# A change to a kernel

A Trainium2 kernel in raw Bass. Each change is traced through the code before it is run; then its result is given, and at the end why.

## The inputs

From the reference program:

~~~python
kernel_name = 'mk_macaron_d2_jaxref_r8_4ea749'
~~~

The reference program's inputs, by name, type and shape:

~~~text
L0_attn_x: float32 [8, 256, 128]
L0_attn_time_decay: float32 [128]
L0_attn_time_first: float32 [128]
L0_attn_W_tm: float32 [128, 384]
L0_attn_g1: float32 [128]
L0_attn_b1: float32 [128]
L0_attn_tmk: float32 [1, 1, 128]
L0_attn_tmv: float32 [1, 1, 128]
L0_attn_tmr: float32 [1, 1, 128]
L0_attn_W_cm: float32 [128, 512]
L0_attn_W_cp: float32 [512, 128]
L0_attn_g2: float32 [128]
L0_attn_b2: float32 [128]
L0_attn_cmk: float32 [1, 1, 128]
L0_attn_cmr: float32 [1, 1, 128]
L0_ffn_w_router: float32 [128, 8]
L0_ffn_fc1_w: float32 [8, 128, 256]
L0_ffn_fc2_w: float32 [8, 128, 128]
L0_ffn_gate_w: float32 [128, 256]
L0_ffn_up_w: float32 [128, 256]
L0_ffn_down_w: float32 [256, 128]
L1_attn_W_in: float32 [256, 128]
L1_attn_W_dt: float32 [16, 128]
L1_attn_b_dt: float32 [16]
L1_attn_W_B: float32 [1024, 128]
L1_attn_W_C: float32 [1024, 128]
L1_attn_W_out: float32 [128, 128]
L1_attn_A_log: float32 [16]
L1_ffn_w12: float32 [8, 256, 128]
L1_ffn_w3: float32 [8, 128, 128]
L1_ffn_shared_w1: float32 [512, 128]
L1_ffn_shared_w2: float32 [512, 128]
L1_ffn_shared_w3: float32 [128, 512]
L1_ffn_router_w: float32 [8, 128]
L1_ffn_expert_bias: float32 [8]
~~~

## The kernel

This version passes the check below. Parts that the changes do not touch are left out, as marked.

~~~python
from contextlib import ExitStack
import concourse.bass as bass
from concourse import mybir
ALU = mybir.AluOpType
ACT = mybir.ActivationFunctionType
AX = mybir.AxisListType
F32 = mybir.dt.float32
F32R = mybir.dt.float32r
BF16 = mybir.dt.bfloat16
U32 = mybir.dt.uint32
P = 128
BATCH, SEQ = 8, 256
TOKENS = BATCH * SEQ
TILES = TOKENS // P
BT = 4
BLK = BT * P
NBLK = TILES // BT
EXPERTS = 8
# ... lines 19 to 22 left out
        self.sem = sem
        self.base = 0
    def at(self, value):
        least = value if isinstance(value, int) else value.min_val
        assert least + self.base > 0
        return value + self.base
# ... lines 29 to 35 left out
class RawWeights:
    def __init__(self, sb, c, tag, jobs, extra=(), one_semaphore=True, raws=None):
        self.jobs, self.extra = jobs, extra
        self.raws = raws or [sb(f"{tag}_rawbuf{k}", [P] + list(j[0]), F32)[:] for k, j in enumerate(jobs)]
# ... lines 40 to 44 left out
    def load(self, sp, some=slice(None)):
        for (shape, parts, hi, lo), raw, (count, total) in list(zip(self.jobs, self.raws, self.arrived))[some]:
# ... lines 47 to 53 left out
def split_hi(nc, act, c, job):
    (shape, parts, hi, lo), raw, (count, total) = job
    act.wait_ge(count.sem, count.at(total))
    nc.scalar.copy(hi, raw).then_inc(c["raw_hi"].sem, 1)
# ... lines 58 to 61 left out
def three_pass(pe, out, weights, moving, start, stop):
    pe.matmul(out, weights[0], moving[0], start=start, stop=False)
    pe.matmul(out, weights[0], moving[1], start=False, stop=False)
    return pe.matmul(out, weights[1], moving[0], start=False, stop=stop)
class FfnKind:
    def __init__(self, weights, softmax, bias=None):
        self.w, self.softmax, self.bias = weights, softmax, bias
        self.units, self.shared = weights.units, weights.shared
def ffn_stream(nc, tag, counts, spare, sb, ps, x, xt, consts, kinds, gate_dram, norm, loads=(), splits=(), out_dram=None, entry=None, begun=False, heads=False, opening=None):
    splits = split_jobs(splits)
    OWN = len(opening[0].jobs) if opening else 0
    LEAD, BEHIND = 4, 2
    ROWS = 4
    RING = 5
    BLOCKS = NBLK * len(kinds)
# ... lines 77 to 88 stand in the diff
    c = counts
    credit = {"down": RING, "sil": 2, "p1": 2, "hhi": RING, "hlo": RING, "prod": 4, "acc_s": 1, "ot": 1, "out": 1, "gts": 1,
              "store": 1, "xt": 1, "lgs": 1}
    for name, k in credit.items():
# ... lines 93 to 95 left out
    def unit(n, u):
        S, U = kind(n).shared, kind(n).units
        if n < BLOCKS - 1:
# ... lines 99 to 108 left out
    def soft(n):
        return n < BLOCKS and kind(n).softmax
    def step(n, k):
# ... lines 112 to 114 left out
        return (n + 1, k - U) if n + 1 < BLOCKS else None
    def cols(n):
        return bass.ts(n % NBLK, BLK)
    def tile_of(n, j):
        return n % NBLK * BT + j
    with ExitStack() as ctx:
        def tile(name, shape, dt=F32):
            return ctx.enter_context(sb(f"{tag}_{name}", shape, dt))
        stats, moments, veps, rstd, xn = (norm[n] for n in ("stats", "moments", "veps", "rstd", "xn"))
        logits_t = tile("logits_t", [EXPERTS, BLK])
        key = tile("key", [P, BT, EXPERTS])
        th = tile("th", [P, BT, EXPERTS])
# ... lines 127 to 136 left out
        gate_row = tile("gate_row", [P, ROWS, BLK])
        sil = tile("sil", [P, 2, BLK])
        p1 = tile("p1", [P, 2, BLK])
        prod = tile("prod", [P, RING, BLK])
        hhi = tile("hhi", [P, RING, BLK], F32R)
        hlo = tile("hlo", [P, RING, BLK], F32R)
        acc_s = tile("acc_s", [P, BLK])
# ... lines 144 to 151 stand in the diff
        rank = consts["iota8"]
        def few(t):
            return t.unsqueeze(2).broadcast_to([P, BT, EXPERTS])
        def turned_logits():
            return ps_t[:, 0:BT * EXPERTS].rearrange("p (j e) -> p j e", j=BT)
        @block.tensor
        def _(pe):
# ... lines 159 to 181 left out
            def turn_x(n):
                pe.wait_ge(c["xn"].sem, c["xn"].at(n + 1))
                pe.wait_ge(c["gts"].sem, c["gts"].at(min(n, BLOCKS)))
                if n > BLOCKS:
                    pe.wait_ge(c["xlo"].sem, c["xlo"].at(n))
                for j in range(BT):
                    last = pe.transpose(ps_t[:, bass.ts(j, P)], xn[:, j], consts["ident"][:])
                last.then_inc(c["xt"].sem, 1)
            def route(n):
                xs = [xhi[:, cols(n)], xlo[:, cols(n)]]
                pe.wait_ge(c["xlo"].sem, c["xlo"].at(n + 1))
                pe.wait_ge(c["lgs"].sem, c["lgs"].at(n))
                three_pass(pe, ps_l[0:EXPERTS, :], [t[:] for t in kind(n).w.router], xs, True, True).then_inc(c["lg"].sem, 1)
            def turn_logits(n):
                pe.wait_ge(c["lgs"].sem, c["lgs"].at(n + 1))
                for j in range(BT):
                    last = pe.transpose(ps_t[:, bass.ts(j, EXPERTS)], logits_t[:, bass.ts(j, P)],
                                        consts["ident"][0:EXPERTS, 0:EXPERTS])
                last.then_inc(c["lgt"].sem, 1)
            def turn_gates(n):
# ... lines 202 to 207 stand in the diff
                for j in range(BT):
                    last = pe.transpose(ps_o[:, bass.ts(j, P)], acc_s[:, bass.ts(j, P)], consts["ident"][:])
                last.then_inc(c["ot"].sem, 1)
            def body(n):
                U = kind(n).units
                for p in range(U):
# ... lines 214 to 219 left out
                    if n + 1 < BLOCKS:
# ... lines 221 to 223 left out
                            turn_gates(n + 1)
                    if n + 2 < HEADED and p == (6 if soft(n + 1) else 7):
                        turn_x(n + 2)
                    if n + 2 < BLOCKS and p == U - 1:
# ... lines 228 to 233 stand in the diff
                pe.wait_ge(c["filled"].sem, c["filled"].at(4))
            if not begun:
                turn_x(0)
            split_up_to(2)
# ... lines 238 to 241 left out
            up(0, 2)
            turn_gates(0)
            turn_x(1)
            up(0, 3)
# ... lines 246 to 251 stand in the diff
            def gate(n, u):
                g = at_unit(n, u)
                act.wait_ge(c["a"].sem, c["a"].at(g + 1))
                act.wait_ge(c["p1"].sem, c["p1"].at(g - 1))
                nc.scalar.activation(sil[:, u % 2], ps_a[:, u % 2], ACT.Silu).then_inc(c["sil"].sem, 1)
            def high(n, u):
# ... lines 258 to 263 left out
                nc.scalar.copy(hhi[:, u % R], prod[:, u % R]).then_inc(c["hhi"].sem, 1)
            def high_x(n):
                act.wait_ge(c["xt"].sem, c["xt"].at(n + 1))
                nc.scalar.copy(xhi[:, cols(n)], ps_t[:]).then_inc(c["xhi"].sem, 1)
            def take_logits(n):
                act.wait_ge(c["lg"].sem, c["lg"].at(n + 1))
                nc.scalar.copy(logits_t[:], ps_l[0:EXPERTS, :]).then_inc(c["lgs"].sem, 1)
            def tanh(n):
                if kind(n).softmax:
                    act.wait_ge(c["gap"].sem, c["gap"].at(n + 1))
                    nc.scalar.activation(gth[:], gap[:], ACT.Tanh, scale=0.5).then_inc(c["gth"].sem, 1)
                else:
                    act.wait_ge(c["lgt"].sem, c["lgt"].at(n + 1))
                    nc.scalar.activation(th[:], turned_logits(), ACT.Tanh, scale=0.5).then_inc(c["gth"].sem, 1)
            def take_gates(n):
                act.wait_ge(c["gt"].sem, c["gt"].at(n + 1))
                act.wait_ge(c["store"].sem, c["store"].at(n))
                nc.scalar.copy(gates_t[:], ps_t[0:EXPERTS * BT, 0:P]).then_inc(c["gts"].sem, 1)
            def take_out(n):
                act.wait_ge(c["down"].sem, c["down"].at(at_unit(n, kind(n).units)))
                act.wait_ge(c["ot"].sem, c["ot"].at(n))
                nc.scalar.copy(acc_s[:], ps_acc[:]).then_inc(c["acc_s"].sem, 1)
            def body(n):
                U = kind(n).units
                for p in range(U):
# ... lines 289 to 293 left out
                    if n + 1 < BLOCKS:
# ... lines 295 to 301 left out
                        high_x(n + 2)
                    if heads and (n, p) == (BLOCKS - 1, 10):
                        high_x(BLOCKS + 2)
                    for k in SPLITS.get((n, p), ()) if splits else ():
# ... lines 306 to 311 stand in the diff
                last = apply_norm(nc, x, entry, m, which)
                if which:
                    last.then_inc(c["r_tok"].sem, 1)
            def own(k):
# ... lines 316 to 334 left out
            for n in range(BLOCKS):
                body(n)
        @block.vector
        def _(dve):
# ... lines 339 to 355 left out
            def measure(n):
                if n >= NBLK:
                    dve.wait_ge(c["out"].sem, c["out"].at(n - NBLK + 1))
                for j in range(BT):
                    last = nc.vector.bn_stats(stats[:, j], x[:, tile_of(n, j)])
                last.then_inc(c["stats"].sem, 1)
                dve.wait_ge(c["stats"].sem, c["stats"].at(n + 1))
                for j in range(BT):
                    last = nc.vector.bn_aggr(moments[:, j], stats[:, j])
                last.then_inc(c["moments"].sem, 1)
# ... lines 366 to 403 left out
            def add_out(n):
                dve.wait_ge(c["ot"].sem, c["ot"].at(n + 1))
                xb = x[:, bass.ts(n % NBLK, BT)]
                nc.vector.scalar_tensor_tensor(out=xb, in0=ps_o[:].rearrange("p (j c) -> p j c", j=BT), scalar=0.5,
                                               in1=xb, op0=ALU.mult, op1=ALU.add).then_inc(c["out"].sem, 1)
            def body(n):
                U = kind(n).units
                for p in range(U):
# ... lines 412 to 418 left out
                    if n + 1 < BLOCKS and p == (1 if kind(n + 1).softmax else 2):
# ... lines 420 to 425 left out
                    if n + 3 < HEADED and p == U - 2:
                        measure(n + 3)
                    if heads and n == BLOCKS - 1:
                        if p == 5:
                            measure(BLOCKS + 2)
                        if p == 8:
                            normal(BLOCKS + 2)
                        if p == 10:
                            low_x(BLOCKS + 2)
                    if entry:
                        next_stage(n, p)
                    for k in DVE_SPLITS.get((n, p), ()) if splits else ():
                        split_lo(nc, dve, c, splits[k], k)
            def next_stats(m):
                take_stats(nc, x, entry, m).then_inc(c["r_st"].sem, 1)
                dve.wait_ge(c["r_st"].sem, c["r_st"].at(m + 1))
                take_moments(nc, entry, m).then_inc(c["r_mom"].sem, 1)
# ... lines 443 to 449 stand in the diff
                if opening:
                    split_lo(nc, dve, c, splits[k], k)
            def landed(k):
# ... lines 453 to 456 left out
            if not begun:
                landed(0)
                measure(0)
# ... lines 460 to 463 left out
                if not opening:
                    measure(1)
                low_x(0)
                if opening:
                    landed(1)
                    measure(1)
            own(3)
            normal(1)
            if not opening:
                measure(2)
# ... lines 474 to 476 left out
            if opening:
                landed(2)
                measure(2)
# ... lines 480 to 485 left out
            for n in range(BLOCKS):
                body(n)
            add_out(BLOCKS - 1)
        @block.gpsimd
        def _(pool):
# ... lines 491 to 498 left out
            def scale(n):
# ... lines 500 to 502 left out
                G.tensor_tensor(rstd[:], veps[:], consts["minus_half"][:, 0:BT], ALU.pow).then_inc(c["rstd"].sem, 1)
            def weights(n):
# ... lines 505 to 542 left out
            if opening:
                G.memset(consts["ident"][:], 0.0).then_inc(c["filled"].sem, 1)
                G.memset(consts["minus_half"][:], -0.5).then_inc(c["filled"].sem, 1)
# ... lines 546 to 563 left out
        def _(sp):
            def rows(n, between=None):
                part = n % NBLK
                sp.wait_ge(c["gts"].sem, c["gts"].at(n + 1))
                sp.dma_start(gate_dram[bass.ts(part, EXPERTS * BT)], gates_t[:]).then_inc(c["stored"].sem, 16)
                sp.wait_ge(c["stored"].sem, c["stored"].at(n * 16 + 16))
                sp.sem_inc(c["store"].sem, 1)
                for e in range(EXPERTS):
# ... lines 572 to 577 left out
                    sp.dma_start(gate_row[:, e % ROWS], source.broadcast_to([P, BLK])).then_inc(c[f"row{e % ROWS}"].sem, 16)
# ... lines 579 to 605 left out
    for n in range(BLOCKS):
# ... lines 607 to 625 left out
def take_stats(nc, x, entry, m):
    for j in range(m * BT, m * BT + BT):
        last = nc.vector.bn_stats(entry["stats"][:, j], x[:, j])
    return last
def take_moments(nc, entry, m):
    for j in range(m * BT, m * BT + BT):
        last = nc.vector.bn_aggr(entry["mom"][:, j], entry["stats"][:, j])
    return last
def scale_norms(nc, pool, c, consts, entry, m):
    G = nc.gpsimd
    some = slice(BT * m, BT * (m + 1))
    r, mean, var = entry["rs"][:, m], entry["mom"][:, some, 0], entry["mom"][:, some, 1]
# ... lines 638 to 642 left out
    G.tensor_tensor(r[:, 2:4].rearrange("p a b -> p (a b)"), r[:, 0:2].rearrange("p a b -> p (a b)"),
                    consts["minus_half"][:, 0:2 * BT], ALU.pow).then_inc(c["r_c1"].sem, 1)
    pool.wait_ge(c["r_c1"].sem, c["r_c1"].at(2 * m + 2))
    G.tensor_tensor(r[:, 5:7], r[:, 2:4], r[:, 4:5].broadcast_to([P, 2, BT]), ALU.mult).then_inc(c["r_rs"].sem, 1)
def apply_norm(nc, x, entry, m, which):
    dst, scale, bias = (("ytok", 2, 5), ("ztok", 3, 6))[which]
    for j in range(BT):
        r = entry["rs"][:, m]
# ... lines 651 to 656 stand in the diff
    for dst, src in (("omk", "tmk"), ("omv", "tmv"), ("omr", "tmr"), ("omck", "cmk"), ("omcr", "cmr")):
        last = V.tensor_scalar(v[dst], v[src], -1.0, 1.0, ALU.mult, ALU.add)
    last.then_inc(c["r_om"].sem, 1)
    V.tensor_tensor(v["nuwh"], v["u"], v["w"], ALU.add).then_inc(c["r_uw"].sem, 1)
    dve.wait_ge(c["r_uw"].sem, c["r_uw"].at(1))
    V.tensor_scalar(v["nuwh"], v["nuwh"], -0.5, None, ALU.mult).then_inc(c["r_vec"].sem, 1)
def prepare_mixing(nc, dve, c, v, consts, entry, w):
    V = nc.vector
    dve.wait_ge(c["r_om"].sem, c["r_om"].at(1))
    for q, om in enumerate(("omk", "omv", "omr")):
        V.tensor_scalar(entry["diag"][:, q], consts["ident"][:], v[om], None, ALU.mult)
    V.tensor_scalar(entry["half_ident"][:], consts["ident"][:], 0.5, None, ALU.mult)
    V.tensor_tensor(w["tm"][:], w["tm"][:], w["tmrow"][:], ALU.mult).then_inc(c["r_prep"].sem, 1)
def rwkv_phase(nc, counts, spare, sb, ps, x, xt, consts, w, v, entry, norm):
    LOW = -1e38
    NS = BLK // SEQ
    T1 = SEQ + 1
    GROWN = 4
    c = counts
    with ExitStack() as ctx:
        def one(name, shape, dt=F32):
            return ctx.enter_context(sb(f"rw_{name}", shape, dt))
        def tiles(name, shape, dt=F32):
            return [one(f"{name}{h}", shape, dt) for h in range(2)]
# ... lines 681 to 692 stand in the diff
        def seqs(t):
            return t.rearrange("p (b t) -> p b t", b=NS)
        def mid(buf):
            return buf[:, :, 1:T1]
        def prev(buf):
            return buf[:, :, 0:SEQ]
        def key_bank(m):
            return mixed[2 * (m % 2)]
        def val_bank(m):
            return mixed[2 * (m % 2) + 1]
        def gate_of(m):
            return ztok[m][:].rearrange("p j c -> p (j c)")
        def kk_bank(n):
            return grown[1 - n % 2]
        @block.tensor
        def _(pe):
            def turn_in(m):
                h = m % 2
                pe.wait_ge(c["r_tok"].sem, c["r_tok"].at(m + 1))
                if m >= 2:
                    pe.wait_ge(c["r_tok2"].sem, c["r_tok2"].at(m - 1))
                    pe.wait_ge(c["r_zf2"].sem, c["r_zf2"].at(m - 1))
                for src, bank in ((ytok, key_bank(m)), (ztok, val_bank(m))):
                    for j in range(BT):
                        last = pe.transpose(bank[:, bass.ts(j, P)], src[m][:, j], ident[:])
# ... lines 718 to 728 stand in the diff
            def mix_val(m):
                mix(m, 1, val_bank(m)).then_inc(c["r_v"].sem, 1)
            def mix_rec(m):
                if m:
                    pe.wait_ge(c["r_tr"].sem, c["r_tr"].at(m))
                mix(m, 2, mixed[4]).then_inc(c["r_r"].sem, 1)
            def turn_x2(m):
# ... lines 736 to 738 left out
                for j in range(BT):
                    b, s = j // 2, j % 2
                    last = pe.transpose(key_bank(m)[:, bass.ts(j, P)], x2[h][:, b, 1 + s * P:1 + (s + 1) * P], ident[:])
                last.then_inc(c["r_t2"].sem, 1)
            def turn_z2(m):
# ... lines 744 to 746 left out
                for j in range(BT):
                    last = pe.transpose(val_bank(m)[:, bass.ts(j, P)], ytok[m][:, j], ident[:])
# ... lines 749 to 755 left out
            def shrink(n):
# ... lines 757 to 760 left out
                pe.matmul(grown[2][:], w["cp"][:, j], sq[n % 2][:], start=j == 0, stop=j == GROWN - 1).then_inc(c["r_vv"].sem, 1)
            def turn_out(m):
                h = m % 2
                pe.wait_ge(c["r_gate"].sem, c["r_gate"].at(m + 1))
                for j in range(BT):
                    b, s = j // 2, j % 2
                    part = grown[2][:, bass.ts(j, P)]
                    pe.matmul(part, x2[h][:, b, 1 + s * P:1 + (s + 1) * P], ident[:], start=True, stop=False)
                    last = pe.matmul(part, tg[h][:, bass.ts(j, P)], half_ident[:], start=False, stop=True)
                last.then_inc(c["r_ot"].sem, 1)
            def head_turn(m):
                pe.wait_ge(c["xn"].sem, c["xn"].at(m + 1))
                pe.wait_ge(c["r_tr"].sem, c["r_tr"].at(NBLK))
# ... lines 774 to 784 stand in the diff
            turn_x2(0)
            turn_z2(0)
            turn_x2(1)
            turn_in(2)
            grow(0)
            grow(1)
            mix_key(2)
# ... lines 792 to 796 left out
            mix_rec(2)
            turn_in(3)
            grow(4)
            shrink(2)
            mix_key(3)
# ... lines 802 to 805 left out
            mix_rec(3)
# ... lines 807 to 833 left out
            shrink(14)
            shrink(15)
            head_turn(0)
            turn_out(3)
# ... lines 838 to 857 stand in the diff
                if m >= 2:
                    act.wait_ge(c["r_x2"].sem, c["r_x2"].at(m - 1))
                A(zf[h][:], val_bank(m)[:], ACT.Identity, bias=v["b1"], scale=v["g1"]).then_inc(c["r_zf"].sem, 1)
            def decays(m):
                h = m % 2
                act.wait_ge(c["r_low"].sem, c["r_low"].at(m + 1))
                A(t1[h][:], t1[h][:], ACT.Exp)
                A(t2[h][:], t2[h][:], ACT.Exp, scale=-1.0).then_inc(c["r_d"].sem, 1)
            def logs(m):
                h = m % 2
                act.wait_ge(c["r_S"].sem, c["r_S"].at(m + 1))
                A(sums[h][:, 1:1 + BLK], sums[h][:, 1:1 + BLK], ACT.Ln).then_inc(c["r_ln"].sem, 1)
            def factors(m):
                h = m % 2
                act.wait_ge(c["r_low2"].sem, c["r_low2"].at(m + 1))
                A(t1[h][:], t1[h][:], ACT.Exp)
                A(t2[h][:], t2[h][:], ACT.Exp, scale=-1.0).then_inc(c["r_e"].sem, 1)
            def thresh(m):
# ... lines 876 to 879 left out
                A(th[h][:], gam[h][:], ACT.Tanh, bias=v["nuwh"], scale=0.5).then_inc(c["r_th"].sem, 1)
            def receive(m):
# ... lines 882 to 885 left out
                A(gate_of(m), mixed[4][:], ACT.Tanh, scale=0.5).then_inc(c["r_tr"].sem, 1)
            def shifted_k(m):
# ... lines 888 to 891 left out
                A(seqs(xpk[h][:]), prev(x2[h]), ACT.Copy, scale=v["omck"]).then_inc(c["r_xk"].sem, 1)
            def shifted_r(m):
# ... lines 894 to 897 left out
                A(seqs(xpr[h][:]), prev(x2[h]), ACT.Copy, scale=v["omcr"]).then_inc(c["r_xr"].sem, 1)
            def tokens2(m):
# ... lines 900 to 903 left out
                for j in range(BT):
                    last = A(ytok[m][:, j], key_bank(m)[:, bass.ts(j, P)], ACT.Identity, bias=rs[h][:, 3, j:j + 1],
                             scale=rs[h][:, 1, j:j + 1])
                last.then_inc(c["r_tok2"].sem, 1)
            def take_z2(m):
# ... lines 909 to 913 left out
                A(zf2[h][:], val_bank(m)[:], ACT.Identity, bias=v["b2"], scale=v["g2"]).then_inc(c["r_zf2"].sem, 1)
            def receive2(m):
                h = m % 2
                act.wait_ge(c["r_rr"].sem, c["r_rr"].at(m + 1))
                A(xpr[h][:], xpr[h][:], ACT.Tanh, scale=0.5).then_inc(c["r_tr2"].sem, 1)
            def head_high(m):
# ... lines 920 to 931 stand in the diff
            decays(1)
            factors(0)
# ... lines 934 to 941 stand in the diff
            take_z(2)
            take_y(2)
            shifted_r(0)
            shifted_r(1)
# ... lines 946 to 951 stand in the diff
            take_z(3)
            take_y(3)
            logs(2)
            receive2(1)
# ... lines 956 to 974 left out
        def _(dve):
            V = nc.vector
            def measure(m):
                take_stats(nc, x, entry, m).then_inc(c["r_st"].sem, 1)
                dve.wait_ge(c["r_st"].sem, c["r_st"].at(m + 1))
                take_moments(nc, entry, m).then_inc(c["r_mom"].sem, 1)
            def running_max(m):
                h = m % 2
                dve.wait_ge(c["r_k"].sem, c["r_k"].at(m + 1))
                for b in range(NS):
                    last = V.tensor_tensor_scan(mx[h][:, b, 1:T1], v["w"].broadcast_to([P, SEQ]),
                                                seqs(key_bank(m)[:])[:, b], LOW, ALU.add, ALU.max)
                last.then_inc(c["r_M"].sem, 1)
            def lead(m):
# ... lines 989 to 992 left out
                V.scalar_tensor_tensor(out=seqs(gam[h][:]), in0=prev(mx[h]), scalar=v["w"], in1=seqs(key_bank(m)[:]),
                                       op0=ALU.add, op1=ALU.subtract).then_inc(c["r_g"].sem, 1)
            def parts(m):
# ... lines 996 to 998 left out
                V.tensor_scalar(t2[h][:], gam[h][:], 0.0, None, ALU.max).then_inc(c["r_low"].sem, 1)
            def total(m):
                h = m % 2
                dve.wait_ge(c["r_d"].sem, c["r_d"].at(m + 1))
                V.tensor_tensor_scan(sums[h][:, 1:1 + BLK], t1[h][:], t2[h][:], 0.0, ALU.mult, ALU.add).then_inc(c["r_S"].sem, 1)
            def lead2(m):
                h = m % 2
                dve.wait_ge(c["r_ln"].sem, c["r_ln"].at(m + 1))
                V.tensor_tensor(gam[h][:], gam[h][:], sums[h][:, 0:BLK], ALU.add).then_inc(c["r_g2"].sem, 1)
            def parts2(m):
# ... lines 1009 to 1011 left out
                V.tensor_scalar(t2[h][:], gam[h][:], 0.0, None, ALU.max).then_inc(c["r_low2"].sem, 1)
            def numerator(m):
# ... lines 1014 to 1016 left out
                V.tensor_tensor(t2[h][:], t2[h][:], val_bank(m)[:], ALU.mult).then_inc(c["r_ev"].sem, 1)
            def numerators(m):
                h = m % 2
                dve.wait_ge(c["r_ev"].sem, c["r_ev"].at(m + 1))
                V.tensor_tensor_scan(aa[h][:, 1:1 + BLK], t1[h][:], t2[h][:], 0.0, ALU.mult, ALU.add).then_inc(c["r_aa"].sem, 1)
            def apart(m):
                h = m % 2
                dve.wait_ge(c["r_aa"].sem, c["r_aa"].at(m + 1))
                V.tensor_tensor(t1[h][:], aa[h][:, 0:BLK], val_bank(m)[:], ALU.subtract).then_inc(c["r_q"].sem, 1)
# ... lines 1026 to 1049 left out
            def wrap(m):
                h = m % 2
                dve.wait_ge(c["r_x2"].sem, c["r_x2"].at(m + 1))
                V.tensor_copy(x2[h][:, :, 0:1], x2[h][:, :, SEQ:T1]).then_inc(c["r_wrap"].sem, 1)
# ... lines 1054 to 1082 left out
            def gated(m):
# ... lines 1084 to 1088 left out
                V.scalar_tensor_tensor(out=tg[h][:], in0=xpr[h][:], scalar=1.0, in1=grown[2][:], op0=ALU.add,
                                       op1=ALU.mult).then_inc(c["r_gate"].sem, 1)
            def add_out(m):
                dve.wait_ge(c["r_ot"].sem, c["r_ot"].at(m + 1))
                xb = x[:, bass.ts(m, BT)]
                V.tensor_tensor(xb, grown[2][:].rearrange("p (j c) -> p j c", j=BT), xb, ALU.add).then_inc(c["r_out"].sem, 1)
# ... lines 1095 to 1112 left out
            def head_low(m):
                dve.wait_ge(c["xhi"].sem, c["xhi"].at(m + 1))
                some = bass.ts(m, BLK)
                V.tensor_tensor(xt[1][:, some], mixed[4][:], xt[0][:, some].bitcast(F32), ALU.subtract).then_inc(c["xlo"].sem, 1)
            dve.wait_ge(c["r_vec"].sem, c["r_vec"].at(1))
            for h in range(2):
# ... lines 1119 to 1128 stand in the diff
            parts(1)
            lead2(0)
            parts2(0)
            total(1)
# ... lines 1133 to 1231 left out
        def _(pool):
            G = nc.gpsimd
            half = consts["minus_half"]
            def scale(m):
# ... lines 1236 to 1272 left out
def mamba_phase(nc, counts, spare, sb, ps, x, xt, consts, w, v, keep, spent):
# ... lines 1274 to 1280 left out
    with ExitStack() as ctx:
        def one(name, shape, dt=F32):
            return ctx.enter_context(sb(f"mb_{name}", shape, dt))
        def tiles(name, shape, dt=F32):
            return [one(f"{name}{h}", shape, dt) for h in range(2)]
# ... lines 1286 to 1293 left out
        yo, ytok = one("yo", [P, P]), one("ytok", [P, 2, P])
# ... lines 1295 to 1324 left out
        ident = consts["ident"]
# ... lines 1326 to 1498 left out
        def _(act):
            A = nc.scalar.activation
            def take_bc(h, m, k, bank):
                act.wait_ge(c["m_bc"].sem, c["m_bc"].at(m * 4 + (k + 1)))
                nc.scalar.copy(bc[h][:, PIECES[k]], bank[:]).then_inc(c["m_bh"].sem, 1)
            def take_yt(h, m):
                act.wait_ge(c["m_Y"].sem, c["m_Y"].at(m * 4 + 4))
                nc.scalar.copy(yt[:], ps_yt[:, 0:3]).then_inc(c["m_yc"].sem, 1)
            def take_y(h, m):
                act.wait_ge(c["m_yT"].sem, c["m_yT"].at(m + 1))
                nc.scalar.copy(yT[0][:], ps_turn).then_inc(c["m_yh"].sem, 1)
            def section(h, m, first=False, more=True):
                for q in range(GROUPS):
                    for t in range(2):
# ... lines 1513 to 1515 left out
                        if t == 0:
                            act.wait_ge(c["m_CB"].sem, c["m_CB"].at(g + 1))
                            nc.scalar.copy(off[q % 2][:], half(q, 0, more)[:, :, P:SEQ]).then_inc(c["m_off"].sem, 1)
# ... lines 1519 to 1524 left out
            def take_x():
                act.wait_ge(c["m_t"].sem, c["m_t"].at(1))
                nc.scalar.copy(xt[0][:, bass.ts(3, BLK)], ps_y[:].rearrange("p j c -> p (j c)")).then_inc(c["m_xh"].sem, 1)
            def take_in(k):
# ... lines 1529 to 1531 left out
                A(zs[:, tiles2], ps_in[k % 2][:, :, P:2 * P], ACT.Copy, scale=0.5).then_inc(c["m_zs"].sem, 1)
            def bend(k):
                act.wait_ge(c["m_zs"].sem, c["m_zs"].at(2 * k + 2))
                A(bent[k][:], zs[:, bass.ts(k, BT)], ACT.Tanh).then_inc(c["m_th"].sem, 1)
            def take_sums(g):
# ... lines 1537 to 1539 left out
                nc.scalar.copy(first[g % 2], sums_of[g][:].rearrange("p t l -> p (t l)")).then_inc(c["m_H"].sem, 1)
# ... lines 1541 to 1548 left out
            A(na[:], na[:], ACT.Ln, bias=1.0).then_inc(c["m_ln"].sem, 1)
# ... lines 1550 to 1553 left out
            nc.scalar.copy(spread_rows(wide[0], 1)[:, LATE], compact(cut_p[0], 1)[:, LATE]).then_inc(c["m_wide"].sem, 1)
# ... lines 1555 to 1574 left out
        def _(dve):
            V = nc.vector
            def row_masks():
# ... lines 1578 to 1583 left out
                V.tensor_reduce(own[:], ident[:].rearrange("p (g k) -> p k g", k=4), AX.X, ALU.add).then_inc(c["m_mask"].sem, 1)
# ... lines 1585 to 1632 left out
            def gated(h, m):
# ... lines 1634 to 1639 left out
                V.tensor_tensor(ytok[:, 1], yo[:], zs[:, m * 2 + 1], ALU.mult).then_inc(c["m_yt"].sem, 1)
# ... lines 1641 to 1718 left out
        def _(pool):
# ... lines 1720 to 1735 left out
            def ranges(h, m):
# ... lines 1737 to 1743 left out
                G.tensor_copy(rows[h][:], starts[:, bass.ds(m * 2, 2)]).then_inc(c["m_mv"].sem, 1)
# ... lines 1745 to 1753 left out
            G.tensor_tensor(rs[:, 1], rs[:, 0], consts["minus_half"][:, 0:BT], ALU.pow).then_inc(c["m_rs"].sem, 1)
            pool.wait_ge(c["m_tok"].sem, c["m_tok"].at(1))
            G.memset(consts["gt_f"][:], 1.0)
            G.memset(consts["le_f"][:], 1.0).then_inc(c["filled"].sem, 1)
# ... lines 1758 to 1785 left out
def program(nc, a, out):
    with ExitStack() as ctx:
        def sb(name, shape, dt):
            return ctx.enter_context(nc.sbuf_tensor(name, shape, dt))
        def sem(name):
            return ctx.enter_context(nc.semaphore(name))
        x = sb("x", [P, TILES, P], F32)
        xt = [sb(f"xt_{s}", [P, TOKENS], F32R) for s in ("hi", "lo")]
        consts = {
            "ident": sb("ident", [P, P], F32),
# ... lines 1796 to 1798 left out
        bias = sb("bias", [P, EXPERTS], F32)
# ... lines 1800 to 1805 left out
        counts.update({n: Count(sem(n)) for n in RWKV_SEMS})
        counts.update({n: counts[spent] if spent else Count(sem(n)) for n, spent in zip(MAMBA_SEMS, SPENT)})
# ... lines 1808 to 1823 left out
        def ps(name, shape, dt):
            return nc.psum_tensor(name, shape, dt)
        def scoped(name, shape, dt):
            return nc.sbuf_tensor(name, shape, dt)
        def owned(scope):
            return lambda name, shape, dt: scope.enter_context(nc.sbuf_tensor(name, shape, dt))
# ... lines 1830 to 1846 left out
        layer0 = ctx.enter_context(ExitStack())
        w0 = FfnWeights(owned(layer0), "w0", 2)
# ... lines 1849 to 1858 left out
        rwkv_scope = layer0.enter_context(ExitStack())
        rw = {n: owned(rwkv_scope)(f"rw_{n}", [P, k, P], F32) for n, k in (("tm", 3), ("cm", 4), ("cp", 4), ("tmrow", 3))}
        names = {"w": "time_decay", "u": "time_first", "g1": "g1", "b1": "b1", "g2": "g2", "b2": "b2", "tmk": "tmk",
                 "tmv": "tmv", "tmr": "tmr", "cmk": "cmk", "cmr": "cmr"}
        vec = owned(rwkv_scope)("rw_vec", [P, len(names) + 6], F32)
        v = {n: vec[:, k:k + 1] for k, n in enumerate(list(names) + ["omk", "omv", "omr", "omck", "omcr", "nuwh"])}
        vectors = []
        for n, full in names.items():
            d = a["L0_attn_" + full]
            d = d.rearrange("(p q) -> p q", q=1) if len(d.shape) == 1 else d.rearrange("q r p -> p (q r)")
            vectors.append((v[n], d))
        entry = {n: owned(rwkv_scope)("rw_" + n, shape, F32) for n, shape in (
# ... lines 1871 to 1877 stand in the diff
        vectors.append((bias[:], a["L1_ffn_expert_bias"].rearrange("(a e) -> a e", a=1).broadcast_to([P, EXPERTS])))
        rw_set = RawWeights(None, counts, "rw", [
            ((3, P), [(lambda r: r.rearrange("p q c -> p (q c)"), a["L0_attn_W_tm"])], None, None),
            ((4, P), [(lambda r: r.rearrange("p q c -> p (q c)"), a["L0_attn_W_cm"])], None, None),
            ((4, P), [(whole, a["L0_attn_W_cp"].rearrange("(q p) c -> p q c", p=P))], None, None),
        ], vectors, raws=[rw[n][:] for n in ("tm", "cm", "cp")])
        v["landed"] = rw_set.arrived[0][1]
        w1_set = RawWeights(owned(raw_scope), counts, "w1", w1_jobs, one_semaphore=False)
# ... lines 1886 to 1890 left out
        def mamba_stage():
            with ExitStack() as scope:
                keep = owned(scope)
                kept.update(zs=keep("mb_zs", [P, TILES, P], F32),
                            u=stage_b[:, 0:TILES * HEADS].rearrange("p (t h) -> p t h", h=HEADS))
                mv = dict(mb_vec, neg_a=keep("mb_nega", [P, HEADS], F32))
                cm = dict(consts)
# ... lines 1898 to 1901 left out
                mamba_phase(nc, counts, spare, scoped, ps, x, xt, cm, mb_w, mv, kept, w0.down)
# ... lines 1903 to 1905 left out
        def ffn_kind(stage):
            return FfnKind(w0, True) if stage == "ffn0" else FfnKind(w1, False, bias)
        for k, stage in enumerate(STAGES):
# ... lines 1909 to 1913 left out
            if stage[:3] == "ffn" and (k == 0 or STAGES[k - 1][:3] != "ffn"):
# ... lines 1915 to 1918 left out
                ffn_stream(nc, f"p{k}", counts, spare, scoped, ps, x, xt, consts, [ffn_kind(n) for n in stages], gate_dram, norm,
                           loads=(lambda sp: w1_set.load(sp, slice(0, 4)), load_rest, mb.load) if k == 0 else (),
                           opening=(w0_set, x_dram, lambda sp: rw_set.load(sp, slice(None, 0))) if k == 0 else None,
                           splits=(w0_set, w1_set) if k == 0 else (mb,) if later == "mamba" else (), heads=later == "mamba", entry=entry if k == 0 else None, begun=k > 0 and STAGES[k - 1] == "rwkv",
# ... lines 1923 to 1958 left out
~~~

## The check

Each version is built for the chip and then run in the instruction-level simulator with its race detector on. The run must end, and the outputs must be finite and agree with the reference within bounds. A version can fail by a data race, a semaphore race, a deadlock, NaN or inf, wrong values, a read of memory that it has not written, or a refusal by the build. The simulator fills memory that was never written with NaN and refuses most reads of bytes that still belong to an earlier tile.

## Change 1, to the kernel above

~~~diff
--- before.py
+++ after.py
@@ -77,12 +77,12 @@
     if heads:
         POOL_SPLITS, DVE_SPLITS = {(4, 8): (0, 1, 2), (5, 8): (3,), (6, 8): (4,)}, {}
     else:
-        POOL_SPLITS, DVE_SPLITS = {(1, 6): (0,), (1, 7): (1,), (1, 8): (2,)}, {(2, 6): (3,), (3, 6): (4,), (3, 8): (5,)}
+        POOL_SPLITS, DVE_SPLITS = {(1, 6): (0,), (1, 7): (1,), (1, 8): (2,)}, {(2, 6): (3,), (3, 2): (4,), (3, 4): (5,)}
     HEADED = BLOCKS + 2 if heads else BLOCKS
     POOL_SPLITS, DVE_SPLITS = [{at: tuple(OWN + k for k in some) for at, some in t.items()} for t in (POOL_SPLITS, DVE_SPLITS)]
     SPLITS = {**POOL_SPLITS, **DVE_SPLITS}
     TAIL = BLOCKS - 1
-    NEXT_STATS = {(TAIL - 1, 3): 0, (TAIL - 1, 5): 1, (TAIL, 8): 2}
+    NEXT_STATS = {(TAIL - 1, 3): 0, (TAIL - 1, 5): 1, (TAIL, 6): 2}
     NEXT_SCALES = {(TAIL - 1, 6): 0, (TAIL - 1, 7): 1, (TAIL, 8): 2}
     NEXT_ROWS = {(TAIL - 1, 8): (0, 0), (TAIL - 1, 9): (0, 1), (TAIL, 1): (1, 0), (TAIL, 3): (1, 1)}
     xhi, xlo = xt
@@ -144,8 +144,7 @@
         ps_a = ctx.enter_context(ps(f"{tag}_ps_a", [P, 2, BLK], F32))
         ps_b = ctx.enter_context(ps(f"{tag}_ps_b", [P, 2, BLK], F32))
         ps_acc = ctx.enter_context(ps(f"{tag}_ps_acc", [P, BLK], F32))
-        ps_t = ctx.enter_context(ps(f"{tag}_ps_t", [P, BLK], F32))
-        ps_l = ctx.enter_context(ps(f"{tag}_ps_l", [P, BLK], F32))
+        ps_t, ps_l = entry["banks"] if entry else [ctx.enter_context(ps(f"{tag}_ps_{n}", [P, BLK], F32)) for n in "tl"]
         ps_o = ctx.enter_context(ps(f"{tag}_ps_o", [P, BLK], F32))
         block = ctx.enter_context(nc.Block())
         gates_w = gates[:].rearrange("p e j -> p j e")
@@ -202,6 +201,19 @@
                 pe.wait_ge(c["gates"].sem, c["gates"].at(n + 1))
                 pe.transpose(ps_t[0:EXPERTS * BT, 0:P], gates[:].rearrange("p e j -> p (e j)"),
                              consts["ident"][:]).then_inc(c["gt"].sem, 1)
+            def next_turn():
+                pe.wait_ge(c["r_tok"].sem, c["r_tok"].at(1))
+                pe.wait_ge(c["gts"].sem, c["gts"].at(BLOCKS))
+                pe.wait_ge(c["lgs"].sem, c["lgs"].at(BLOCKS))
+                for src, bank in (("ytok", ps_t), ("ztok", ps_l)):
+                    for j in range(BT):
+                        last = pe.transpose(bank[:, bass.ts(j, P)], entry[src][0][:, j], consts["ident"][:])
+                last.then_inc(c["r_tt"].sem, 1)
+            def next_mix():
+                pe.wait_ge(c["r_prep"].sem, c["r_prep"].at(1))
+                pe.wait_ge(c["r_y0"].sem, c["r_y0"].at(1))
+                pe.wait_ge(c["r_zf"].sem, c["r_zf"].at(1))
+                mix_block(pe, entry, ps_t, 0, entry["y0"], entry["zf"]).then_inc(c["r_k"].sem, 1)
             def turn_out(n):
                 pe.wait_ge(c["acc_s"].sem, c["acc_s"].at(n + 1))
                 pe.wait_ge(c["out"].sem, c["out"].at(n))
@@ -228,6 +240,8 @@
                         route(n + 2)
                     if heads and (n, p) == (BLOCKS - 1, 9):
                         turn_x(BLOCKS + 2)
+                    if entry and (n, p) == (TAIL, 3):
+                        next_turn()
             for name, k in credit.items():
                 pe.sem_inc(c[name].sem, k)
             if opening:
@@ -246,6 +260,8 @@
             route(1)
             for n in range(BLOCKS):
                 body(n)
+            if entry:
+                next_mix()
             turn_out(BLOCKS - 1)
         @block.scalar
         def _(act):
@@ -306,6 +322,14 @@
                         split_hi(nc, act, c, splits[k])
                     if entry and (n, p) in NEXT_ROWS:
                         next_rows(*NEXT_ROWS[n, p])
+                    if entry and (n, p) == (TAIL, 5):
+                        act.wait_ge(c["r_tt"].sem, c["r_tt"].at(1))
+                        take_turned(nc, entry["y0"], ps_t).then_inc(c["r_y0"].sem, 1)
+                    if entry and (n, p) == (TAIL, 6):
+                        act.wait_ge(c["r_vec"].sem, c["r_vec"].at(1))
+                        v = entry["vec"]
+                        nc.scalar.activation(entry["zf"][:], ps_l[:], ACT.Identity, bias=v["b1"],
+                                             scale=v["g1"]).then_inc(c["r_zf"].sem, 1)
                 take_out(n)
             def next_rows(m, which):
                 act.wait_ge(c["r_rs"].sem, c["r_rs"].at(m + 1))
@@ -443,7 +467,7 @@
             def next_stage(n, p):
                 if (n, p) in NEXT_STATS:
                     next_stats(NEXT_STATS[n, p])
-                if (n, p) == (TAIL, 8):
+                if (n, p) == (TAIL, 5):
                     prepare_vectors(nc, dve, c, entry["vec"])
                     prepare_mixing(nc, dve, c, entry["vec"], consts, entry, entry["weights"])
             def own(k):
@@ -651,6 +675,14 @@
         last = nc.scalar.activation(entry[dst][m][:, j], x[:, m * BT + j], ACT.Identity, bias=r[:, bias, j:j + 1],
                                     scale=r[:, scale, j:j + 1])
     return last
+def mix_block(pe, entry, bank, q, y0, zf):
+    sequences = bank[:].rearrange("p (b t) -> p b t", t=SEQ)
+    pe.matmul(bank[:], entry["weights"]["tm"][:, q], zf[:], start=True, stop=False)
+    return pe.matmul(sequences, entry["diag"][:, q], y0[:, :, 0:SEQ], start=False, stop=True)
+def take_turned(nc, y0, bank):
+    sequences = bank[:].rearrange("p (b t) -> p b t", t=SEQ)
+    nc.scalar.copy(y0[:, :, 1:SEQ + 1], sequences)
+    return nc.scalar.copy(y0[:, :, 0:1], sequences[:, :, 0:1])
 def prepare_vectors(nc, dve, c, v):
     V = nc.vector
     dve.wait_ge(c["rw_raw"].sem, c["rw_raw"].at(v["landed"]))
@@ -681,12 +713,13 @@
         stats1, mom1, rs1, ytok, ztok, diag, half_ident = (entry[n] for n in (
             "stats", "mom", "rs", "ytok", "ztok", "diag", "half_ident"))
         stats, mom, rs = tiles("stat2", [P, BT, 6]), tiles("mom2", [P, BT, 2]), tiles("rs2", [P, 4, BT])
-        y0, mx, x2 = (tiles(n, [P, NS, T1]) for n in ("y0", "mx", "x2"))
-        zf, gam, t1, t2, th = (tiles(n, [P, BLK]) for n in ("zf", "gam", "t1", "t2", "th"))
+        mx, x2 = (tiles(n, [P, NS, T1]) for n in ("mx", "x2"))
+        gam, t1, t2, th = (tiles(n, [P, BLK]) for n in ("gam", "t1", "t2", "th"))
+        y0, zf = [entry["y0"], one("y01", [P, NS, T1])], [entry["zf"], one("zf1", [P, BLK])]
         sums, aa = (tiles(n, [P, 1 + BLK]) for n in ("sums", "aa"))
         zf2, xpk, xpr, tg = (tiles(n, [P, BLK]) for n in ("zf2", "xpk", "xpr", "tg"))
         kx, sq = tiles("kx", [P, BLK]), tiles("sq", [P, BLK])
-        mixed = [ctx.enter_context(ps(f"rw_m{k}", [P, BLK], F32)) for k in range(5)]
+        mixed = list(entry["banks"]) + [ctx.enter_context(ps(f"rw_m{k}", [P, BLK], F32)) for k in range(2, 5)]
         grown = [ctx.enter_context(ps(f"rw_g{k}", [P, BLK], F32)) for k in range(3)]
         block = ctx.enter_context(nc.Block())
         ident = consts["ident"]
@@ -718,11 +751,8 @@
                 last.then_inc(c["r_tt"].sem, 1)
             def mix(m, q, bank):
                 h = m % 2
-                pe.matmul(bank[:], w["tm"][:, q], zf[h][:], start=True, stop=False)
-                return pe.matmul(seqs(bank[:]), diag[:, q], prev(y0[h]), start=False, stop=True)
+                return mix_block(pe, entry, bank, q, y0[h], zf[h])
             def mix_key(m):
-                if m == 0:
-                    pe.wait_ge(c["r_prep"].sem, c["r_prep"].at(1))
                 pe.wait_ge(c["r_y0"].sem, c["r_y0"].at(m + 1))
                 pe.wait_ge(c["r_zf"].sem, c["r_zf"].at(m + 1))
                 mix(m, 0, key_bank(m)).then_inc(c["r_k"].sem, 1)
@@ -774,11 +804,9 @@
                 for j in range(BT):
                     last = pe.transpose(mixed[4][:, bass.ts(j, P)], norm["xn"][:, j], ident[:])
                 last.then_inc(c["xt"].sem, 1)
-            turn_in(0)
             turn_in(1)
-            mix_key(0)
+            mix_rec(0)
             mix_key(1)
-            mix_rec(0)
             mix_val(0)
             mix_rec(1)
             mix_val(1)
@@ -838,20 +866,19 @@
         @block.scalar
         def _(act):
             A = nc.scalar.activation
-            def tokens(m):
-                h = m % 2
+            def tokens(m, which):
                 act.wait_ge(c["r_rs"].sem, c["r_rs"].at(m + 1))
                 if m >= 2:
                     act.wait_ge(c["r_tt"].sem, c["r_tt"].at(m - 1))
-                apply_norm(nc, x, entry, m, 0)
-                apply_norm(nc, x, entry, m, 1).then_inc(c["r_tok"].sem, 1)
+                last = apply_norm(nc, x, entry, m, which)
+                if which:
+                    last.then_inc(c["r_tok"].sem, 1)
             def take_y(m):
                 h = m % 2
                 act.wait_ge(c["r_tt"].sem, c["r_tt"].at(m + 1))
                 if m >= 2:
                     act.wait_ge(c["r_x2"].sem, c["r_x2"].at(m - 1))
-                nc.scalar.copy(mid(y0[h]), seqs(key_bank(m)[:]))
-                nc.scalar.copy(y0[h][:, :, 0:1], seqs(key_bank(m)[:])[:, :, 0:1]).then_inc(c["r_y0"].sem, 1)
+                take_turned(nc, y0[h], key_bank(m)).then_inc(c["r_y0"].sem, 1)
             def take_z(m):
                 h = m % 2
                 act.wait_ge(c["r_tt"].sem, c["r_tt"].at(m + 1))
@@ -920,12 +947,8 @@
                 act.wait_ge(c["xt"].sem, c["xt"].at(m + 1))
                 nc.scalar.copy(xt[0][:, bass.ts(m, BLK)], mixed[4][:]).then_inc(c["xhi"].sem, 1)
             act.wait_ge(c["r_vec"].sem, c["r_vec"].at(1))
-            tokens(2)
-            take_y(0)
-            take_z(0)
             take_y(1)
             take_z(1)
-            tokens(3)
             decays(0)
             receive(0)
             logs(0)
@@ -934,8 +957,11 @@
             thresh(0)
             logs(1)
             receive(1)
+            tokens(2, 0)
             thresh(1)
             factors(1)
+            tokens(2, 1)
+            tokens(3, 0)
             tokens2(0)
             shifted_k(0)
             take_z2(0)
@@ -946,6 +972,7 @@
             shifted_k(1)
             tokens2(1)
             decays(2)
+            tokens(3, 1)
             take_z2(1)
             receive(2)
             receive2(0)
@@ -1119,10 +1146,10 @@
                 V.memset(mx[h][:, :, 0:1], LOW)
                 V.memset(sums[h][:, 0:1], 0.0)
                 V.memset(aa[h][:, 0:1], 0.0)
-            measure(3)
             running_max(0)
             lead(0)
             parts(0)
+            measure(3)
             running_max(1)
             total(0)
             lead(1)
@@ -1871,7 +1898,9 @@
             ("stats", [P, TILES, 6]), ("mom", [P, TILES, 2]), ("rs", [P, NBLK, 7, BT]), ("diag", [P, 3, P]), ("half_ident", [P, P]))}
         for n in ("ytok", "ztok"):
             entry[n] = [owned(rwkv_scope)(f"rw_{n}{h}", [P, BT, P], F32) for h in range(NBLK)]
-        entry.update(vec=v, weights=rw)
+        entry.update(vec=v, weights=rw, y0=owned(rwkv_scope)("rw_y00", [P, BT * P // SEQ, SEQ + 1], F32),
+                     zf=owned(rwkv_scope)("rw_zf0", [P, BLK], F32),
+                     banks=[rwkv_scope.enter_context(ps(f"rw_m{k}", [P, BLK], F32)) for k in range(2)])
         raw_scope = rwkv_scope.enter_context(ExitStack())
         for q, n in enumerate(("tmk", "tmv", "tmr")):
             vectors.append((rw["tmrow"][:, q], a["L0_attn_" + n].rearrange("q r p -> q (r p)").broadcast_to([P, P])))
~~~

### Trace

1. Hunks in order.
   - Tables: DVE_SPLITS 4 and 5 move to (3,2) and (3,4). NEXT_STATS 2 moves to (TAIL,6).
   - `ps_t, ps_l` come from `entry["banks"]` when there is an entry.
   - PE gains `next_turn` (waits r_tok, gts, lgs; increments r_tt) and `next_mix` (waits r_prep, r_y0, r_zf; increments r_k), called at (TAIL,3) and after the bodies.
   - ACT gains a y0 copy at (TAIL,5) and the zf activation at (TAIL,6).
   - DVE's prepare calls move from (TAIL,8) to (TAIL,5).
   - `mix_block` and `take_turned` become module functions.
   - rwkv: y0[0], zf[0] and mixed[0:2] come from entry. PE drops turn_in(0) and mix_key(0), and mix_rec(0) moves up. ACT splits `tokens`. DVE's measure(3) moves after parts(0).
   - program: y0, zf and two banks are allocated in rwkv_scope.

2. PSUM count. NBLK = 2048/128/4 = 4 and BLK = 512, so a [P, BLK] F32 tensor is one 2 KiB bank. The ffn with entry holds ps_a 2, ps_b 2, ps_acc 1, ps_o 1 and banks 2, which is 8. rwkv holds banks 2, `range(2, 5)` 3 and grown 3, again 8. The chip has 8. A later ffn without entry needs 8 of its own, so rwkv_scope must be closed by then. It is a separate ExitStack inside layer0, and its closing line is left out. The scope also holds the rwkv weights, which points to a close after rwkv, but no printed line shows it.

3. Names and shapes. `ps` is defined before the entry lines, and `rw_m0`, `rw_m1` do not clash with rw_m2..4. y0 is [P, 512//256 = 2, 257], equal to [P, NS, T1]; zf is [P, 512]. `list(entry["banks"])` gives mixed five members, with key_bank(0) = mixed[0] = ps_t and val_bank(0) = mixed[1] = ps_l. `next_turn` sends ytok to ps_t and ztok to ps_l, the same pairing as turn_in(0). In `mix_block` the stationary and moving operands are F32 in SBUF and the output is one bank: legal for TensorE. `take_turned` has ScalarE read PSUM and write SBUF: legal.

4. SBUF. y0 (2 x 257 x 4 = 2056 bytes) and zf (2048 bytes) now live through the first ffn beside the raw buffers, about 4 KiB more; rwkv itself is level. The first ffn's total cannot be formed from the printed lines.

5. Is ps_t free when `next_turn` writes it? Its last user is turn_gates(3), read by take_gates(3), which increments gts. The wait is `c["gts"].at(BLOCKS)`, value 4 in the numbering where rows(n) waits at(n + 1), so it covers take_gates(3). Earlier readers of ps_t (high_x, low_x, the logits) precede route, then gates(3), which turn_gates waits for. For ps_l, take_logits(3) increments lgs and `at(BLOCKS)` covers it. With n = TAIL no further turn_x, route or turn_gates follows, each being guarded by n + 1 or n + 2 < BLOCKS. Both banks are free.

6. Source of the transposes. ytok[0] and ztok[0] are written by next_rows(0,0) at (2,8) and (0,1) at (2,9). r_tok rises to 1 on the second, and ACT is an in-order queue, so the wait r_tok >= 1 covers both. Could PE at (3,3) hold back what ACT needs to reach (2,9)? PE leads by LEAD = 4 units and by then has issued the matmuls of block 2's units; no cycle shows.

7. ACT side. At (3,5) it waits r_tt >= 1, which `next_turn` increments on its last transpose; PE matmuls finish in program order, so both banks are full. At (3,6) the zf read of ps_l rests on that same wait. The scale and bias g1, b1 are DMA data: ACT waits r_vec, which DVE raises after `dve.wait_ge(c["rw_raw"].sem, ...)`, so the load precedes transitively.

8. Could r_vec at (3,6) deadlock? DVE raises it at (3,5), one iteration earlier than ACT needs it. Left at (3,8) it would have been a danger; the hunk moves it. DVE at (3,5) waits for the rw load, part of it issued by SP in `load_rest`, whose position is left out. The same holds for raw jobs 4 and 5, now wanted at (3,2) and (3,4) by both split_hi and split_lo. The three loads are started along the stream with mb.load last; no printed line puts load_rest behind something DVE does only after those points. This cannot be closed fully, but it shows no fault.

9. raw_hi order. Splits 3, 4, 5 keep their order on both ACT and DVE, and SPLITS is merged from the same tables, so the counts by k stay aligned.

10. NEXT_STATS 2 at (3,6) reads x tiles 8..11, written by add_out(2) within DVE's body(3). The position of add_out is left out. For block 1 the stats stand at (2,5), reading what add_out(1) wrote in body(2), so the add falls by p = 5 unless the table treats blocks differently. The Trainium skill's VectorE page warns that same-engine read-after-write is not made safe by the drain. Here `dve.wait_ge(c["r_uw"].sem, ...)` and the r_om wait at (3,5) lie between, each on an instruction later than that add. Pool's scale 2 at (3,8) waits on moments that now arrive earlier.

11. `next_mix` overwrites ps_t. Its reader is the y0 copy, and `c["r_y0"].at(1)` is on the second of the two copies. zf is covered by r_zf >= 1; diag and tm by r_prep >= 1. In the group, the first matmul has start=True over the bank and the second accumulates. It comes after all of body(3), and ACT reaches (3,6) without needing turn_out(3), so take_out(3) and turn_out(3) follow with no cycle.

12. Semaphore totals. r_tt: 1 from `next_turn`, then turn_in(1), (2), (3), total 4 as before. r_y0, r_zf and r_k: 1 plus three each. A base adjustment at the end of rwkv therefore still agrees. take_y(1) waits r_tt >= 2, met only by turn_in(1).

13. rwkv PE: turn_in(1), mix_rec(0) into mixed[4], mix_key(1) (r_y0, r_zf >= 2), mix_val(0) into ps_l. The r_zf and r_prep waits dropped with mix_key(0) were done by `next_mix` on the same engine. mix_rec(1) waits r_tr >= 1 from receive(0), which waits for mix_rec(0). In order.

14. rwkv ACT. tokens(2,0) needs r_rs >= 3, from the ffn's pool work. tokens(2,1) raises r_tok to 3 before tokens2(0) and take_z2(0); turn_in(2) needs r_tok 3, r_tok2 1 and r_zf2 1. tokens(3,0) needs r_rs >= 4, from measure(3), after parts(0). DVE's running_max(0) needs r_k 1, already raised, and printed lead(0) and parts(0) work shows no ACT need. tokens(3,1) follows decays(2), which needs r_low 3 from mix_key(2); PE issues mix_key(2) before turn_in(3), which needs r_tok 4. No cycle. ytok and ztok have one buffer per m, so late writes touch nobody, and x block 3 is unchanged until add_out(3).

15. y0[0] and zf[0] are next written by take_y(2) and take_z(2), behind r_x2 >= 1 as printed.

16. Weighing. No fault is met on the printed lines. The riskiest new access is `next_turn` writing ps_t and ps_l while the ffn still owns them; `c["gts"].at(BLOCKS)` and `c["lgs"].at(BLOCKS)` close it. What remains open is SBUF room for 4 KiB in the first ffn, the closing of rwkv_scope, and the place of load_rest on SP. The forecast is a pass, with a build refusal or a deadlock the likeliest alternatives.

Verdict before the run: it passes the check (chance of passing: 78 in 100).

### Result

The version passed the check. It also gave the right result on a Trainium2 chip.

## Why change 1 passed

A near version read memory that it had not written, or went out of bounds:

~~~text
RuntimeError: Attempt to read data for psum tensor rw_m0 (id: 12) accessed memory that's potentially conflicting with
  - p0_ps_t (line 147, 
~~~

From that version to this one:

~~~diff
--- before.py
+++ after.py
@@ -145,6 +145,5 @@
         ps_b = ctx.enter_context(ps(f"{tag}_ps_b", [P, 2, BLK], F32))
         ps_acc = ctx.enter_context(ps(f"{tag}_ps_acc", [P, BLK], F32))
-        ps_t = ctx.enter_context(ps(f"{tag}_ps_t", [P, BLK], F32))
-        ps_l = ctx.enter_context(ps(f"{tag}_ps_l", [P, BLK], F32))
+        ps_t, ps_l = entry["banks"] if entry else [ctx.enter_context(ps(f"{tag}_ps_{n}", [P, BLK], F32)) for n in "tl"]
         ps_o = ctx.enter_context(ps(f"{tag}_ps_o", [P, BLK], F32))
         block = ctx.enter_context(nc.Block())
@@ -721,7 +720,6 @@
         zf2, xpk, xpr, tg = (tiles(n, [P, BLK]) for n in ("zf2", "xpk", "xpr", "tg"))
         kx, sq = tiles("kx", [P, BLK]), tiles("sq", [P, BLK])
-        banks = {n: ctx.enter_context(ps(f"rw_{n}", [P, BLK], F32)) for n in ("m2", "m3", "m4", "g0", "g1", "m0", "m1", "g2")}
-        mixed = [banks[f"m{k}"] for k in range(5)]
-        grown = [banks[f"g{k}"] for k in range(3)]
+        mixed = list(entry["banks"]) + [ctx.enter_context(ps(f"rw_m{k}", [P, BLK], F32)) for k in range(2, 5)]
+        grown = [ctx.enter_context(ps(f"rw_g{k}", [P, BLK], F32)) for k in range(3)]
         block = ctx.enter_context(nc.Block())
         ident = consts["ident"]
@@ -1902,5 +1900,6 @@
             entry[n] = [owned(rwkv_scope)(f"rw_{n}{h}", [P, BT, P], F32) for h in range(NBLK)]
         entry.update(vec=v, weights=rw, y0=owned(rwkv_scope)("rw_y00", [P, BT * P // SEQ, SEQ + 1], F32),
-                     zf=owned(rwkv_scope)("rw_zf0", [P, BLK], F32))
+                     zf=owned(rwkv_scope)("rw_zf0", [P, BLK], F32),
+                     banks=[rwkv_scope.enter_context(ps(f"rw_m{k}", [P, BLK], F32)) for k in range(2)])
         raw_scope = rwkv_scope.enter_context(ExitStack())
         for q, n in enumerate(("tmk", "tmv", "tmr")):
~~~

The weakest place is the hand-over of `r_k`. The first phase writes block 0's key mix through `mix_block(pe, entry, ps_t, 0, ...)`, and rwkv's `running_max(0)` reads it through `key_bank(0)`, which is `mixed[0]`. It holds because `ps_t, ps_l = entry["banks"]` and `mixed = list(entry["banks"]) + ...` name one pair of tensors, allocated in `rwkv_scope`, so neither is freed between the phases.

The near version allocated `ps_t` in the stream and `rw_m0` again in rwkv, in the order m2, m3, m4, g0, g1, m0, m1, g2. Counting banks, `ps_t` is the sixth (after 2 + 2 + 1) and `m0` is the sixth, so the order likely aimed at the same bytes. The message refuses that: a read of `rw_m0` meets bytes of `p0_ps_t`. The deciding rule comes from the message and the check: the simulator refuses most reads made under a new tensor name at the same address while the bytes still belong to the earlier tensor. Which instruction read is not printed; `running_max(0)` is likely. No chip run of the near version is shown.

Freeing of the banks is closed by `c["gts"].at(BLOCKS)` and `c["lgs"].at(BLOCKS)`, which come after the last readers.

The trace in hindsight. Steps 3 and 5 decided it: step 3 found `key_bank(0)` to be the same tensor as `ps_t`, and step 5 found both banks drained before `next_turn`. The trace did not state the ownership rule that the near version broke. One clause of step 5 is false: the turned logits do not precede route, since `turn_logits(n)` waits on `lgs`, which `take_logits(n)` raises after `route(n)`; they are read after route and before gates(3), so the step's conclusion stands. The guard of `turn_x` is also `HEADED`, which equals BLOCKS only without `heads`. Step 6's statement of how far PE has got, step 8's content and place of `load_rest`, step 10's place of add_out and step 14's claim on lead(0) and parts(0) rested on left-out lines or inference. The pass settles the open doubts for this program: SBUF room for the 2056 + 2048 = 4104 extra bytes, the closing of `rwkv_scope` before a later stream needs eight banks, and the absence of a deadlock at the moved splits and vectors.

To carry over. When a change lets one phase leave data in PSUM for the next, check that both phases use one tensor allocated in a scope that outlives both; a read of that data through a second tensor placed at the same bank is refused by the simulator.
